# A change to a kernel

A Trainium2 kernel in raw Bass. Each change is traced through the code before it is run; then its result is given, and at the end why.

## The inputs

From the reference program:

~~~python
kernel_name = 'mk_xattn_ffn_d1_seqx_r4_ab06d1'
~~~

The reference program's inputs, by name, type and shape:

~~~text
x: float32 [4, 1024, 256]
ctx_1024: float32 [4, 64, 256]
mask_Bx1xSxS2_ik1: int32 [4, 1, 1024, 64]
L0_xattn_Wq: float32 [256, 256]
L0_xattn_bq: float32 [256]
L0_xattn_Wk: float32 [256, 16]
L0_xattn_bk: float32 [16]
L0_xattn_Wv: float32 [256, 16]
L0_xattn_bv: float32 [16]
L0_xattn_Wo: float32 [256, 256]
L0_xattn_bo: float32 [256]
L0_ffn_mix_kernel: float32 [3, 256]
L0_ffn_W1: float32 [9, 256, 64]
L0_ffn_b1: float32 [9, 64]
L0_ffn_W2: float32 [9, 64, 256]
L0_ffn_b2: float32 [9, 256]
L0_ffn_Wo1: float32 [256, 64]
L0_ffn_bo1: float32 [64]
L0_ffn_Wo2: float32 [64, 9]
L0_ffn_bo2: float32 [9]
L0_ffn_gamma: float32 [256]
L0_ffn_beta: float32 [256]
~~~

## The kernel

This version passes the check below. Parts that the changes do not touch are left out, as marked.

~~~python
from contextlib import ExitStack
import numpy as np
import concourse.bass as bass
from concourse import mybir
F32 = mybir.dt.float32
F32R = mybir.dt.float32r
BF16 = mybir.dt.bfloat16
I32 = mybir.dt.int32
ALU = mybir.AluOpType
ACT = mybir.ActivationFunctionType
AX = mybir.AxisListType
P = 128
B, S, D = 4, 1024, 256
SK = 64
H, DK = 16, 16
NPATH, DM = 9, 64
CH = 512
NJ = S // CH
NT = CH // P
KD = D // P
NPAIR = H // 2
NM = 5
EPS = 1e-5
# ... lines 24 to 62 left out
def layer_program(nc, x, ctx, mask, Wq, bq, Wk, bk, Wv, bv, Wo, bo, mixk, W1, b1, W2, b2,
                  Wo1, bo1, Wo2, bo2, gamma, beta, consts, out):
    with ExitStack() as stack:
        def sb(name, shape, dt=F32):
            return stack.enter_context(nc.sbuf_tensor(name, shape, dt))
        def sem(name):
            return stack.enter_context(nc.semaphore(name))
# ... lines 70 to 72 left out
        wqh, wql = sb("wqh", [P, KD, D], F32R), sb("wql", [P, KD, D], F32R)
        w1h, w1l = sb("w1h", [P, KD, NM * P], F32R), sb("w1l", [P, KD, NM * P], F32R)
        w2h, w2l = sb("w2h", [P, NM, D], F32R), sb("w2l", [P, NM, D], F32R)
        wo = sb("wo", [P, KD, D])
        wo2 = sb("wo2", [P, NPATH])
# ... lines 78 to 80 left out
        bqs = sb("bqs", [P, KD])
        bks = sb("bks", [P, 1])
        bvs = sb("bvs", [P, DK])
        bos, gms, bts = sb("bos", [P, D]), sb("gms", [P, D]), sb("bts", [P, D])
        b1s = sb("b1s", [P, NM])
        bo2s = sb("bo2s", [P, NPATH])
# ... lines 87 to 90 left out
        krep = sb("krep", [P, B, SK])
        vall = sb("vall", [P, B, DK])
        kmx = sb("kmx", [P, 4 * SK], F32R)
# ... lines 94 to 100 stand in the diff
        mb = sb("mb", [P, NT, 2, SK], BF16)
        mT = sb("mT", [P, NJ, CH], BF16)
        ln1 = ln_buffers("1")
        ln2 = ln_buffers("2")
        ln3 = ln_buffers("3")
        xh1 = sb("xh1", [P, NT, D])
        xTh, xTl = sb("xTh", [P, KD, CH], F32R), sb("xTl", [P, KD, CH], F32R)
        q = sb("q", [P, KD, CH])
        qr = sb("qr", [P, KD, CH], F32R)
        mx = sb("mx", [P, NT, H])
        nm = sb("nm", [P, NT, 4, 2 * H], BF16)
        nmT = sb("nmT", [P, CH], BF16)
        e = sb("e", [P, NPAIR, CH])
        ctx_in = e[0:SK, 0:2, :].rearrange("p a (b d) -> p (a b) d", d=D)
# ... lines 115 to 117 left out
        osb = sb("osb", [P, KD, CH])
        x1 = sb("x1", [P, NJ, NT, D])
        xh2 = sb("xh2", [P, NJ, NT, D])
# ... lines 121 to 124 left out
        hs = sb("hs", [P, NM, CH])
# ... lines 126 to 130 left out
        w1_32 = hs_flat[:, 0:KD * NM * P].rearrange("p (c n) -> p c n", c=KD)
        w2_32 = hs_flat[:, KD * NM * P:KD * NM * P + NM * D].rearrange("p (m n) -> p m n", m=NM)
# ... lines 133 to 135 left out
        oh = sb("oh", [P, NT, DM], BF16)
        x1b = sb("x1b", [P, NJ, NT, D])
        xh2f = sb("xh2f", [P, NT, D])
        y = sb("y", [P, NT, D])
        bc32 = y[:, 0, :].rearrange("p (c n) -> p c n", c=KD)
        ps = stack.enter_context(nc.psum_tensor("ps", [P, 8, CH], F32))
        ident = cst[:, C_ID:C_ID + P]
        ident_b = cst[:, C_IB:C_IB + P // 2].bitcast(BF16)
        mask_ident = cst[:, C_MI:C_MI + CH // 2].bitcast(BF16)
        max_rows = cst[:, C_SM:C_SM + 2 * SK].bitcast(BF16)
        def bf16_bank(bank):
            return ps[:, bank, 0:CH // 2].bitcast(BF16)
# ... lines 148 to 153 left out
        s_bc32, s_bcr = sem("spread_constants_loaded"), sem("spread_constants_rounded")
        s_init = sem("memsets_done")
        s_wqh, s_wql, s_w1h, s_w1l = sem("wq_hi"), sem("wq_lo"), sem("w1_hi"), sem("w1_lo")
# ... lines 157 to 167 stand in the diff
        s_mTp, s_mT = sem("maskT_in_psum"), sem("maskT_copied")
        s_xTp, s_xTh, s_xTl = sem("xT_in_psum"), sem("xT_hi"), sem("xT_lo")
        s_qp, s_q, s_qr = sem("q_in_psum"), sem("q_copied"), sem("q_rounded")
        s_sn, s_mx = sem("scores_for_max"), sem("max_taken")
# ... lines 172 to 178 left out
        s_x2p, s_x2T = sem("x2T_in_psum"), sem("x2T_copied")
        s_early1, s_early2, s_early, s_earlyh = sem("early_one_term"), sem("early_two_terms"), sem("early_mixed"), sem("early_hi")
# ... lines 181 to 193 left out
        def at(b, per_row, n):
            return b * per_row + n
# ... lines 196 to 198 left out
        SPREAD_BANKS = (0, 1, 4, 5)
        def quarter(g):
            return slice(32 * g, 32 * g + 32)
# ... lines 202 to 208 stand in the diff
        LAST_GROUPS = ((0, 1), (2,), (3,))
        BEFORE_TAIL = NJ * (B - 1)
        TAIL_LN = (ln3, ln2)
        NFA, NFV, NU = NM, NM + 3, 2 * NM + 3
        class Path:
            def __init__(self, filled, read_by_act, read_by_dve, hi_done, lo_done):
                self.s_f, self.s_fa, self.s_fv, self.s_hh, self.s_hl = filled, read_by_act, read_by_dve, hi_done, lo_done
            def filled(self, b, j, use):
                return self.count(b, j, NU, self.uses.index(use) + 1)
            def read_by_act(self, b, j, n):
                return self.count(b, j, NFA, n)
            def read_by_dve(self, b, j, n):
                return self.first + self.count(b, j, NFV, n)
        class Usual(Path):
# ... lines 223 to 226 left out
            def count(self, b, j, per, n):
                return at(b, NJ * per, j * per + n)
# ... lines 229 to 243 left out
        class Last(Path):
            uses = ["h4", "h0", "h1", "gate", "h2", "h3", "rep0", "rep1", "rep2", "rep3", "rep4", "w2a", "w2b", "w2c"]
            banks = {"h4": 4, "h0": 0, "h1": 1, "h2": 2, "h3": 3, "gate": 5, "rep0": 0, "rep1": 1, "rep2": 2, "rep3": 3,
# ... lines 247 to 249 left out
            def count(self, b, j, per, n):
                return n
# ... lines 252 to 265 left out
        usual, last = Usual(s_f, s_fa, s_fv, s_hh, s_hl), Last(s_lf, s_lfa, s_lfv, s_lhh, s_lhl)
# ... lines 267 to 272 left out
        def _(sp):
# ... lines 274 to 279 left out
            def next_inputs(b, j):
# ... lines 281 to 284 left out
                sp.dma_start(xin[:, j], xr[:, b + 1, j]).then_inc(s_x[j], 16)
# ... lines 286 to 331 left out
        def _(pe):
# ... lines 333 to 361 left out
            def mask_transposed(b, j, mask_bank):
                pe.wait_ge(s_mb, at(b, NJ, j + 1))
                if mask_bank == 2:
                    pe.wait_ge(s_mx, at(b, NJ * NT, j * NT))
# ... lines 366 to 370 left out
            def t1(b, j, bank, mask_bank=2):
# ... lines 372 to 380 left out
                pe.wait_ge(s_qr, at(b, NJ, j))
                for c in range(KD):
                    if bank == 0:
                        pe.wait_ge(s_x2T, at(b, NJ * KD, (j - 2) * KD + c + 1))
                    for k in range(NT):
                        mm = nc.tensor.transpose(ps[:, bank + c, k * P:(k + 1) * P], xh1[:, k, c * P:(c + 1) * P], ident)
# ... lines 387 to 389 left out
            def wq(b, j, bank, first_f=False):
# ... lines 391 to 393 left out
                elif bank == 0:
                    pe.wait_ge(s_x2T, at(b, NJ * KD, (j - 1) * KD))
                for m in range(KD):
                    ms = slice(m * P, (m + 1) * P)
                    two_pass(ps[:, bank + m, :], (lambda k: wqh[:, k, ms], lambda k: wql[:, k, ms]), lambda k: xTh[:, k, :])
                    third_pass(ps[:, bank + m, :], lambda k: wqh[:, k, ms], lambda k: xTl[:, k, :]).then_inc(s_qp, 1)
            def scores_for_max(b, j, k, banks):
                if k == 0:
# ... lines 402 to 417 stand in the diff
                for m in range(KD):
                    for a in range(2):
                        r = half_rows(a)
                        mm = nc.tensor.matmul(ps[:, bank + a, m * 256:(m + 1) * 256], qr[r, m, ks], kmx[r, :],
                                              start=False, stop=(m == KD - 1))
                mm.then_inc(s_sn, 1)
# ... lines 424 to 430 left out
            def scores_transposed(b, j, t, front):
                if t == 0:
# ... lines 433 to 438 left out
                    pe.wait_ge(s_mx, at(b, NJ * NT, (j + 1) * NT))
                for g in range(4):
                    if t and g % 2 == 0:
                        pe.wait_ge(s_e, at(b, NJ * 4, j * 4 + g // 2 + 1))
                    nc.tensor.matmul(ps[:, 2 + g, :], kst[quarter(g), :], q[quarter(g), t, :], start=True, stop=False)
                for g in (0, 2, 1, 3):
                    r = half_rows(g // 2)
                    nc.tensor.matmul(ps[:, 2 + g, :], mask_ident[r, 0:P], mT[r, j, :], start=False, stop=False)
                if t == 0:
                    pe.wait_ge(s_nT, at(b, NJ, j + 1))
                for g in range(4):
                    nc.tensor.matmul(ps[:, 2 + g, :], max_rows[quarter(g), t * P:(t + 1) * P], nmT[quarter(g), :],
                                     start=False, stop=True).then_inc(s_st, 1)
            def pv(b, j, front, f):
                pe.wait_ge(s_km, at(b, 3, 3))
                if front and f:
# ... lines 455 to 466 stand in the diff
                                              e[:, p, k * P:(k + 1) * P], start=(p == 0), stop=(p == NPAIR - 1))
                mm.then_inc(s_dn, 1)
            def spread(b, j):
                pe.wait_ge(s_rd, at(b, NJ, j + 1))
                pe.wait_ge(s_osb, at(b, NJ, j + 1))
                for c in range(KD):
                    for k in range(NT):
                        mm = nc.tensor.matmul(ps[:, SPREAD_BANKS[k], c * P:(c + 1) * P], bc[quarter(k), c, :],
                                              rDs[quarter(k), :], start=True, stop=True)
                mm.then_inc(s_bc, 1)
            def project_out(b, j, tiles):
                pe.wait_ge(s_oT, at(b, 2 * NJ, 2 * j + tiles[0] // 2 + 1))
                for k in tiles:
                    for c in range(KD):
                        mm = nc.tensor.matmul(ps[:, k // 2, (k % 2) * D:(k % 2 + 1) * D], osb[:, c, k * P:(k + 1) * P],
# ... lines 482 to 490 left out
            def take_slot(b, j, use, L):
                if L is last:
                    if use == "h4":
                        pe.wait_ge(s_x2T, at(b, NJ * KD, NJ * KD))
# ... lines 495 to 515 left out
            def w1(b, j, m, L=usual):
# ... lines 517 to 521 left out
                third_pass(o, lambda k: w1h[:, k, ms], lambda k: xml[:, k, js]).then_inc(L.s_f, 1)
# ... lines 523 to 544 left out
            def w2_product(b, j, k, terms, L=usual):
# ... lines 546 to 551 left out
                for m in range(NM):
                    r = rows_of(m)
                    if terms == "hi":
                        if k == 0:
                            pe.wait_ge(L.s_hh, L.count(b, j, NM, m + 1))
                        nc.tensor.matmul(o, L.hi(m, r)[:, ks], w2h[0:r, m, :], start=(m == 0), stop=False)
                        nc.tensor.matmul(o, L.hi(m, r)[:, ks], w2l[0:r, m, :], start=False, stop=False)
                    else:
                        if k == 0:
                            pe.wait_ge(L.s_hl, L.first + L.count(b, j, NM, m + 1))
                        mm = nc.tensor.matmul(o, L.lo(m, r)[:, ks], w2h[0:r, m, :], start=False, stop=(m == NM - 1))
                if k == L.w2[group][-1] and terms == "lo":
                    mm.then_inc(L.s_f, 1)
            def w2_tiles(b, j, tiles, L=usual):
                for k in tiles:
                    w2_product(b, j, k, "hi", L)
                    w2_product(b, j, k, "lo", L)
            def step(n, front, f, after, late=None):
                banks = banks_for_max(n, f)
# ... lines 571 to 576 stand in the diff
                    scores_transposed(*n, 1, front)
                if f:
                    w1(*f, 0)
                    w1(*f, 4)
                if n and not late:
                    scores_transposed(*n, 1, front)
                if front and not late and n != (0, 0):
                    wq(*front, fb)
                if not n:
                    values()
# ... lines 587 to 599 stand in the diff
                    t1(*after, 6, 1)
                if n:
                    spread(*n)
                if f:
                    rep(*f, 1)
                    if front:
                        scores_for_max(*front, 0, banks)
# ... lines 607 to 613 stand in the diff
                    wq(*after, fb)
                if n:
                    project_out(*n, (0, 1))
                if f:
                    rep(*f, 3)
                    if front:
                        scores_for_max(*front, 2, banks)
# ... lines 621 to 623 left out
                if f and front:
                    scores_for_max(*front, 3, banks)
                if f and front:
                    w2_tiles(*f, (0, 1, 2, 3))
                elif f:
# ... lines 629 to 685 left out
        def _(act):
# ... lines 687 to 698 left out
            def split_ffn_weights():
                act.wait_ge(s_wf, 16 * WF_LOADS)
                nc.scalar.activation(w1h[:, :, :], w1_32, ACT.Copy).then_inc(s_w1h, 1)
                nc.scalar.activation(w2h[:, 0:4, :], w2_32[:, 0:4, :], ACT.Copy)
                r = DM + NPATH
                nc.scalar.activation(w2h[0:r, 4, :], w2_32[0:r, 4, :], ACT.Copy).then_inc(s_w2h, 1)
# ... lines 705 to 707 left out
            def copies_t1(b, j, bank, first=False, mask_bank=2):
# ... lines 709 to 711 left out
                act.wait_ge(s_qp, at(b, NJ * KD, j * KD))
                for c in range(KD):
                    act.wait_ge(s_xTp, at(b, NJ * KD, j * KD + c + 1))
                    nc.scalar.activation(xTh[:, c, :], ps[:, bank + c, :], ACT.Copy).then_inc(s_xTh, 1)
                if first:
                    mask_copy(b, j, mask_bank)
            def q_copy(b, j, bank):
                if (b, j) == (0, 0):
                    act.wait_ge(s_bq, 16)
                act.wait_ge(s_st, at(b, NJ * NPAIR, j * NPAIR))
# ... lines 722 to 727 stand in the diff
                nc.scalar.activation(nmT[:, :], bf16_bank(bank), ACT.Copy).then_inc(s_nT, 1)
            def softmax_exp(b, j, half):
                act.wait_ge(s_dn, at(b, NJ, j))
                for i in (2 * half, 2 * half + 1):
                    act.wait_ge(s_st, at(b, NJ * NPAIR, j * NPAIR + 2 * i + 2))
                    bank = 2 + 2 * (i % 2)
                    nc.scalar.activation(e[:, 2 * i:2 * i + 2, :], ps[:, bank:bank + 2, :], ACT.Exp).then_inc(s_e, 1)
            def pv_copy(b, j):
                act.wait_ge(s_o, at(b, NJ, j + 1))
                act.wait_ge(s_wo, at(b, 2 * NJ, 2 * j))
                nc.scalar.activation(osb[:, :, :], ps[:, 0:2, :], ACT.Copy).then_inc(s_osb, 1)
            def copy_t2(b, j, bank=0):
                act.wait_ge(s_xm, at(b, NJ * KD, 0))
                for c in range(KD):
                    act.wait_ge(s_x2p, at(b, NJ * KD, j * KD + c + 1))
                    nc.scalar.activation(x2T[:, c, 1 + j * CH:1 + (j + 1) * CH], ps[:, bank + c, :], ACT.Copy).then_inc(s_x2T, 1)
            def layernorm1_apply(b, j):
                act.wait_ge(s_xTp, at(b, NJ * KD, j * KD))
                act.wait_ge(s_ln1b, at(b, NJ, j + 1))
                for k in range(NT // 2 if (b, j) == (0, 0) else NT):
                    a = nc.scalar.activation(xh1[:, k, :], xin[:, j, k, :], ACT.Identity,
                                             bias=ln1[5][:, k:k + 1], scale=ln1[7][:, k:k + 1])
                a.then_inc(s_ln1, 1)
            def layernorm2_apply(b, j):
                act.wait_ge(s_ln2b, at(b, NJ, j + 1))
                for k in range(NT):
                    a = nc.scalar.activation(xh2[:, j, k, :], x1[:, j, k, :], ACT.Identity,
                                             bias=ln2[5][:, k:k + 1], scale=ln2[7][:, k:k + 1])
                a.then_inc(s_ln2, 1)
            def mixed_hi(b, j):
                for c in range(KD):
                    act.wait_ge(s_xm, at(b, NJ * KD, j * KD + c + 1))
                    nc.scalar.activation(xmh[:, c, j * CH:(j + 1) * CH], xm[:, c, :], ACT.Copy).then_inc(s_xmh, 1)
            def early_mixed_hi(b):
                for c in range(KD):
                    act.wait_ge(s_early, at(b, KD, c + 1))
                    nc.scalar.activation(xmh[:, c, 0:CH - 1], xm[:, c, 0:CH - 1], ACT.Copy).then_inc(s_earlyh, 1)
            def hidden(b, j, m, L=usual):
                act.wait_ge(L.s_f, L.filled(b, j, f"h{m}"))
                bank = L.bank(j, f"h{m}")
                if L is not last and m == 0:
                    act.wait_ge(s_hl, 1 + at(b, NJ * NM, j * NM))
                if m == 4:
                    if L is last:
                        act.wait_ge(s_dn, at(b, NJ, NJ))
                        act.wait_ge(s_f, usual.filled(b, 0, "gate"))
                    nc.scalar.activation(thT[DM:, :], ps[DM:, bank, :], ACT.Tanh, bias=b1s[DM:, 4:5]).then_inc(s_th, 1)
                    nc.scalar.activation(L.h(4, slice(0, DM)), ps[0:DM, bank, :], ACT.Identity,
                                         bias=b1s[0:DM, 4:5]).then_inc(L.s_fa, 1)
                else:
                    nc.scalar.activation(L.h(m), ps[:, bank, :], ACT.Identity, bias=b1s[:, m:m + 1]).then_inc(L.s_fa, 1)
            def keep_xh2(b, j):
                act.wait_ge(s_yg, 1 + at(b, NJ, j))
                nc.scalar.activation(xh2f[:, :, :], xh2[:, j], ACT.Copy).then_inc(s_xh2f, 1)
            def selected_hi(b, j, m, L=usual):
                act.wait_ge(L.s_fv, L.read_by_dve(b, j, m + 2))
# ... lines 784 to 804 stand in the diff
                    if front:
                        q_copy(*front, 0 if f else 6)
                if f:
# ... lines 808 to 816 left out
                if f:
                    hidden(*f, 2)
                    hidden(*f, 3)
                    keep_xh2(*f)
                    for m in range(NM):
# ... lines 822 to 827 stand in the diff
                    copies_t1(*after, 6, False, 1)
                if f:
                    layernorm2_apply(*n)
# ... lines 831 to 846 left out
            act.wait_ge(s_w1l, 1)
            act.wait_ge(s_w2l, 1)
            act.wait_ge(s_ones, 1)
# ... lines 850 to 874 left out
            for i, half in enumerate(HALVES):
                act.wait_ge(s_tb, i + 1)
                for k in half:
                    a = nc.scalar.activation(xh2f[:, k, :], xh2f[:, k, :], ACT.Identity,
                                             bias=ln3[5][:, k:k + 1], scale=ln3[7][:, k:k + 1])
                a.then_inc(s_tn, 1)
        @block.vector
        def _(dve):
# ... lines 883 to 896 left out
            def keys():
                dve.wait_ge(s_setup_pe, 2)
                v.tensor_scalar(krep[:, :, :], ps[:, 4, 0:B * SK].rearrange("p (b s) -> p b s", b=B), bks[:, 0:1],
                                float(DK) ** -0.5, ALU.add, ALU.mult).then_inc(s_setup_v, 1)
            def values():
                dve.wait_ge(s_setup_pe, 3)
                v.tensor_tensor(vall[:, :, :], ps[:, 1, 0:B * DK].rearrange("p (b d) -> p b d", b=B),
                                bvs[:, :].rearrange("p (b d) -> p b d", b=1).broadcast_to([P, B, DK]),
                                ALU.add).then_inc(s_setup_v, 1)
            def wq_lo():
                dve.wait_ge(s_wqh, 1)
                v.tensor_tensor(wql[:, :, :], wq32, wqh[:, :, :].bitcast(F32), ALU.subtract).then_inc(s_wql, 1)
            def first_layernorm1_upper():
                dve.wait_ge(s_ln1b, 1)
                for k in range(NT // 2, NT):
                    a = v.tensor_scalar(xh1[:, k, :], xin[:, 0, k, :], ln1[7][:, k:k + 1], ln1[5][:, k:k + 1], ALU.mult, ALU.add)
                a.then_inc(s_ln1d, 1)
            def layernorm2_apply(b, j):
                dve.wait_ge(s_ln2b, at(b, NJ, j + 1))
# ... lines 916 to 931 stand in the diff
                    a = v.scalar_tensor_tensor(out=x(k), in0=x(k), scalar=TAIL_LN[i // 2][3][:, k:k + 1], in1=gms[:, :],
                                               op0=ALU.subtract, op1=ALU.mult)
                a.then_inc(s_lyg, 1)
            def plus_x1(dst, x, x1_beta, i):
# ... lines 936 to 938 left out
                for k in HALVES[i % 2]:
                    a = v.scalar_tensor_tensor(out=dst[:, k, :], in0=x(k), scalar=TAIL_LN[i // 2][7][:, k:k + 1],
                                               in1=x1_beta[:, k, :], op0=ALU.mult, op1=ALU.add)
                return a
            def row_stats(src, ln, tiles):
                for k in tiles:
                    a = v.bn_stats(ln[0][:, k].rearrange("p a c -> p (a c)"), src(k))
# ... lines 946 to 963 stand in the diff
            def normalise(dst, src, ln, s_r, s_done, count, tiles=range(NT)):
                dve.wait_ge(s_r, count)
                for k in tiles:
                    a = v.tensor_scalar(dst(k), src(k), ln[3][:, k:k + 1], ln[7][:, k:k + 1], ALU.subtract, ALU.mult)
                a.then_inc(s_done, 1)
# ... lines 969 to 975 stand in the diff
                                0, MASKED, ALU.is_equal, ALU.mult).then_inc(s_mb, 1)
            def x_lo(b, j, bank):
                dve.wait_ge(s_qp, at(b, NJ * KD, j * KD))
                for c in range(KD):
                    dve.wait_ge(s_xTh, at(b, NJ * KD, j * KD + c + 1))
                    a = v.tensor_tensor(xTl[:, c, :], ps[:, bank + c, :], xTh[:, c, :].bitcast(F32), ALU.subtract)
                a.then_inc(s_xTl, 1)
            def q_round(b, j):
                for m in range(KD):
                    dve.wait_ge(s_q, at(b, NJ * KD, j * KD + m + 1))
                    a = v.tensor_copy(qr[:, m, :], q[:, m, :])
# ... lines 987 to 993 stand in the diff
            def split_max(b, j):
                dve.wait_ge(s_mx, at(b, NJ * NT, (j + 1) * NT))
                maxima = mx[:, :, :].rearrange("p k (r h) -> p k r h", r=1).broadcast_to([P, NT, 4, H])
                v.tensor_copy(nm[:, :, :, 0:H], maxima).then_inc(s_nmh, 1)
                dve.wait_ge(s_nmh, at(b, NJ, j + 1))
                v.tensor_tensor(nm[:, :, :, H:2 * H], maxima, nm[:, :, :, 0:H], ALU.subtract).then_inc(s_nm, 1)
            def invert(b, j):
                dve.wait_ge(s_dn, at(b, NJ, j + 1))
                v.reciprocal(rD[:, :], ps[:, 2, 0:P]).then_inc(s_inv, 1)
# ... lines 1003 to 1006 left out
                v.scalar_tensor_tensor(out=rDs[:, :], in0=rDs[:, :].bitcast(F32), scalar=cst[:, C_LO:C_LO + 1], in1=rD[:, :],
                                       op0=ALU.mult, op1=ALU.add).then_inc(s_rd, 1)
            def attn_normalise(b, j):
                dve.wait_ge(s_bc, at(b, NJ, j + 1))
                dve.wait_ge(s_osb, at(b, NJ, j + 1))
                for half in range(2):
                    h, banks = slice(2 * half * P, 2 * (half + 1) * P), slice(SPREAD_BANKS[2 * half], SPREAD_BANKS[2 * half] + 2)
                    o = osb[:, :, h].rearrange("p c (k t) -> p k c t", k=2)
                    v.tensor_tensor(o, o, ps[:, banks, 0:KD * P].rearrange("p k (c t) -> p k c t", c=KD),
                                    ALU.mult).then_inc(s_oT, 1)
            def x1_stats(b, j, half):
# ... lines 1018 to 1021 left out
                v.tensor_tensor(x1[:, j, h, :], ps[:, half, :].rearrange("p (k d) -> p k d", d=D), x1[:, j, h, :],
                                ALU.add).then_inc(s_x1, 1)
# ... lines 1024 to 1033 stand in the diff
                        dve.wait_ge(s_xml, at(b, NJ * KD, 0))
                    else:
                        dve.wait_ge(s_xml, at(b, NJ * KD, (j - 1) * KD + c + 1))
                        dve.wait_ge(s_xmh, at(b, NJ * KD, (j - 1) * KD + c + 1))
                    v.tensor_scalar(xm[:, c, m], x2T[:, c, t:t + last], mks[:, 0, c:c + 1], None, ALU.mult).then_inc(sems[0], 1)
                    dve.wait_ge(sems[0], n)
                    v.scalar_tensor_tensor(out=xm[:, c, m], in0=x2T[:, c, t + 1:t + 1 + last], scalar=mks[:, 1, c:c + 1],
                                           in1=xm[:, c, m], op0=ALU.mult, op1=ALU.add).then_inc(sems[1], 1)
                    dve.wait_ge(sems[1], n)
                    v.scalar_tensor_tensor(out=xm[:, c, m], in0=x2T[:, c, t + 2:t + 2 + last], scalar=mks[:, 2, c:c + 1],
# ... lines 1044 to 1051 stand in the diff
                v.tensor_tensor(edge[:, :, :], x2T[:, :, CH - 1:CH + 2], mks[:, :, :].rearrange("p t c -> p c t"),
                                ALU.mult).then_inc(s_edge, 1)
                dve.wait_ge(s_edge, b + 1)
                v.tensor_reduce(xm[:, :, col], edge[:, :, :], AX.X, ALU.add).then_inc(s_xm, KD)
# ... lines 1056 to 1059 left out
                v.tensor_tensor(xml[:, :, col], xm[:, :, col], xmh[:, :, col].bitcast(F32), ALU.subtract).then_inc(s_xml, KD)
            def mixed_lo(b, j):
                for c in range(KD):
                    dve.wait_ge(s_xmh, at(b, NJ * KD, j * KD + c + 1))
                    js = slice(j * CH, (j + 1) * CH)
                    v.tensor_tensor(xml[:, c, js], xm[:, c, :], xmh[:, c, js].bitcast(F32), ALU.subtract).then_inc(s_xml, 1)
            def argmax(b, j, L=usual):
# ... lines 1067 to 1069 left out
                scores, found = [ps[:, bank, i * NT * NPATH:(i + 1) * NT * NPATH].rearrange("p (k n) -> p k n", n=NPATH)
                                 for i in range(2)]
                v.tensor_tensor(scores, scores, bo2s[:, :].rearrange("p (k n) -> p k n", k=1).broadcast_to([P, NT, NPATH]),
                                ALU.add).then_inc(s_gsum, 1)
# ... lines 1074 to 1081 left out
                v.tensor_tensor(found, found, iota, ALU.mult).then_inc(s_gcand, 1)
# ... lines 1083 to 1085 left out
                v.tensor_tensor(oh[:, :, 0:NPATH], iota, per_tile(gidx), ALU.is_equal).then_inc(s_oh, 1)
            def select(b, j, m, L=usual):
# ... lines 1088 to 1090 left out
                v.tensor_tensor(L.selected(m, r), L.h(m, slice(0, r)), ps[0:r, L.bank(j, f"rep{m}"), :],
                                ALU.mult).then_inc(L.s_fv, 1)
            def last_selected_lo(b, j, m):
                r = rows_of(m)
                dve.wait_ge(s_lhh, m + 1)
                v.tensor_tensor(last.lo(m, r), last.selected(m, r), last.hi(m, r).bitcast(F32), ALU.subtract).then_inc(s_lhl, 1)
            def residual(b, j, group, L=usual):
                c = at(b, NJ, j + 1)
                if group == 0 and L is not last:
                    dve.wait_ge(s_xh2f, c)
                use, tiles = ("w2a", "w2b", "w2c")[group], L.w2[group]
                dve.wait_ge(L.s_f, L.filled(b, j, use))
                k, n = tiles[0], len(tiles)
                product = ps[:, L.bank(j, use), 0:n * D].rearrange("p (k d) -> p k d", d=D)
                x = xh2f[:, k:k + n, :] if L is not last else xh2[:, 1, k:k + n, :]
                v.tensor_tensor(x if L is not last else product, x, product, ALU.add).then_inc(L.s_fv, 1)
            def residual_row_stats(b, j, group, L=usual):
                dve.wait_ge(L.s_fv, L.read_by_dve(b, j, NFV - 1 + group))
                row_stats(L.x, TAIL_LN[L is last], L.w2[group]).then_inc(s_ln3s, 1)
            def residual_stats(b, j, half):
# ... lines 1111 to 1117 stand in the diff
                dve.wait_ge(s_ln3s, 2 * BEFORE_TAIL + stats)
                for k in tiles:
                    a = v.bn_aggr(ln[1][:, k, 0:2], ln[0][:, k].rearrange("p a c -> p (a c)"))
                a.then_inc(s_ln3p, 1)
                dve.wait_ge(s_ln3p, BEFORE_TAIL + i + 1)
                v.tensor_scalar(ln[3][:, t], ln[1][:, t, 0], sign, None, ALU.mult)
                v.tensor_scalar(ln[6][:, t], ln[1][:, t, 1], EPS, None, ALU.add).then_inc(s_ln3v, 1)
            def layernorm3_apply(b, j):
                c = at(b, NJ, j + 1)
                normalise(lambda k: xh2f[:, k, :], lambda k: xh2f[:, k, :], ln3, s_ln3r, s_ln3, c)
            def step(n, front, f, after, late=None):
# ... lines 1129 to 1146 stand in the diff
                if f:
                    argmax(*f)
# ... lines 1149 to 1155 stand in the diff
                    x_lo(*after, 6)
                if n:
                    attn_normalise(*n)
                if f:
                    select(*f, 1)
                    select(*f, 2)
                    if front:
                        take_max(*front, 0, banks)
                        take_max(*front, 1, banks)
                    select(*f, 3)
                    select(*f, 4)
                    if front:
                        take_max(*front, 2, banks)
                    if n:
                        x1_stats(*n, 0)
                        x1_stats(*n, 1)
                    if front:
# ... lines 1173 to 1182 stand in the diff
                if f:
                    residual(*f, 0)
# ... lines 1185 to 1198 left out
                elif n and front:
# ... lines 1200 to 1222 left out
            v.memset(e[DM:, 4, :], 1.0).then_inc(s_lones, 1)
# ... lines 1224 to 1242 left out
            plus_x1(last_y, last.x, x1[:, 1], 2).then_inc(s_lyo, 1)
            times_gamma(last.x, 3)
            plus_x1(last_y, last.x, x1[:, 1], 3).then_inc(s_lyo, 1)
        @block.gpsimd
        def _(pool):
# ... lines 1248 to 1253 left out
            def operands(b):
                pool.wait_ge(s_st, at(b, NJ * NPAIR, 0))
                g.tensor_tensor(kmx[:, :].rearrange("p (h s) -> p h s", h=4), krep[:, bass.ds(b, 1), :].broadcast_to([P, 4, SK]),
                                cst[:, C_D4:C_D4 + 4 * SK].rearrange("p (h s) -> p h s", h=4), ALU.mult).then_inc(s_km, 1)
                g.tensor_tensor(kst[:, :].rearrange("p (h s) -> p h s", h=2), krep[:, bass.ds(b, 1), :].broadcast_to([P, 2, SK]),
                                cst[:, C_D2:C_D2 + 2 * SK].rearrange("p (h s) -> p h s", h=2), ALU.mult).then_inc(s_km, 1)
            def value_operand(b):
# ... lines 1261 to 1263 left out
                g.tensor_tensor(vd[:, :].rearrange("p (h d) -> p h d", h=2), vall[:, bass.ds(b, 1), :].broadcast_to([P, 2, DK]),
                                cst[:, C_VM:C_VM + 32].rearrange("p (h d) -> p h d", h=2), ALU.mult).then_inc(s_km, 1)
            def rstd(ln, s_v, s_r, c):
                pool.wait_ge(s_v, c)
                g.tensor_tensor(ln[7][:, :], ln[6][:, :], halfneg[:, :], ALU.pow).then_inc(s_r, 1)
            def rstd1(b, j):
                c = at(b, NJ, j + 1)
                rstd(ln1, s_ln1v, s_ln1r, c)
                pool.wait_ge(s_ln1r, c)
                g.tensor_tensor(ln1[5][:, :], ln1[3][:, :], ln1[7][:, :], ALU.mult).then_inc(s_ln1b, 1)
            def rstd2(b, j):
                c = at(b, NJ, j + 1)
# ... lines 1276 to 1281 stand in the diff
                pool.wait_ge(s_x[j], at(b, 16, 16))
                for k in range(NT):
                    a = g.tensor_tensor(x1[:, j, k], xin[:, j, k], bos[:, :], ALU.add)
                a.then_inc(s_xb, 1)
            def last_x1_beta():
                pool.wait_ge(s_ln2, B * NJ)
                for k in range(NT):
                    a = g.tensor_tensor(x1[:, 1, k], x1[:, 1, k], bts[:, :], ALU.add)
                a.then_inc(s_lx1b, 1)
            def add_beta(b, j):
                pool.wait_ge(s_yo, at(b, NJ, j))
                for k in range(NT):
                    a = g.tensor_tensor(x1b[:, j, k], x1[:, j, k], bts[:, :], ALU.add)
                a.then_inc(s_x1b, 1)
            def mixed_lo(b, j):
                for c in range(KD):
                    pool.wait_ge(s_xmh, at(b, NJ * KD, j * KD + c + 1))
                    js = slice(j * CH, (j + 1) * CH)
                    g.tensor_tensor(xml[:, c, js], xm[:, c, :], xmh[:, c, js].bitcast(F32), ALU.subtract).then_inc(s_xml, 1)
            def early_mixed_lo(b):
                for c in range(KD):
                    pool.wait_ge(s_earlyh, at(b, KD, c + 1))
                    js = slice(0, CH - 1)
                    g.tensor_tensor(xml[:, c, js], xm[:, c, js], xmh[:, c, js].bitcast(F32), ALU.subtract).then_inc(s_earlyl, 1)
# ... lines 1306 to 1317 left out
            def tail_rstd(i):
                t = slice(HALVES[i % 2][0], HALVES[i % 2][-1] + 1)
                pool.wait_ge(s_ln3v, BEFORE_TAIL + i + 1)
                g.tensor_tensor(TAIL_LN[i // 2][7][:, t], TAIL_LN[i // 2][6][:, t], halfneg[:, t], ALU.pow).then_inc(s_ln3r, 1)
            def tail_bias(i):
                t = slice(HALVES[i][0], HALVES[i][-1] + 1)
                pool.wait_ge(s_ln3r, BEFORE_TAIL + i + 1)
                g.tensor_tensor(ln3[5][:, t], ln3[3][:, t], ln3[7][:, t], ALU.mult).then_inc(s_tb, 1)
# ... lines 1326 to 1337 left out
            def selected_lo(b, j, m, L=usual):
                pool.wait_ge(L.s_hh, L.count(b, j, NM, m + 1))
                r = rows_of(m)
                g.tensor_tensor(L.lo(m, r), L.selected(m, r), L.hi(m, r).bitcast(F32), ALU.subtract).then_inc(L.s_hl, 1)
            def step(n, front, f, after, next_f):
# ... lines 1343 to 1360 left out
                        pool.wait_ge(s_wo_in, 32)
                    add_bo(*front, next_f)
# ... lines 1363 to 1370 stand in the diff
                    rstd(ln3, s_ln3v, s_ln3r, at(f[0], NJ, f[1] + 1))
                if f:
# ... lines 1373 to 1419 left out
~~~

## The check

Each version is built for the chip and then run in the instruction-level simulator with its race detector on. The run must end, and the outputs must be finite and agree with the reference within bounds. A version can fail by a data race, a semaphore race, a deadlock, NaN or inf, wrong values, a read of memory that it has not written, or a refusal by the build. The simulator fills memory that was never written with NaN and refuses most reads of bytes that still belong to an earlier tile.

## Change 1, to the kernel above

~~~diff
--- before.py
+++ after.py
@@ -94,7 +94,7 @@
         kst = sb("kst", [P, 2 * SK])
         vd = sb("vd", [P, 2 * DK])
         def ln_buffers(n):
-            return (sb(f"st{n}", [P, NT, 2, 3]), sb(f"su{n}", [P, NT, 3]), sb(f"dm{n}", [P, NT]), sb(f"mu{n}", [P, NT]),
+            return (sb(f"st{n}", [P, NT, 2, 3]), sb(f"su{n}", [P, NT, 2]), sb(f"dm{n}", [P, NT]), sb(f"mu{n}", [P, NT]),
                     sb(f"va{n}", [P, NT]), sb(f"vb{n}", [P, NT]), sb(f"ve{n}", [P, NT]), sb(f"rs{n}", [P, NT]))
         xin = sb("xin", [P, NJ, NT, D])
         min_ = sb("min_", [P, NJ, NT, SK], I32)
@@ -157,11 +157,11 @@
         s_w2h, s_w2l, s_ones = sem("w2_hi"), sem("w2_lo"), sem("b2_selector_ones")
         s_setup_pe, s_setup_v = sem("setup_products"), sem("setup_copies")
         s_km = sem("score_operands_built")
-        s_ln1s, s_ln1h, s_ln1p = sem("ln1_stats"), sem("ln1_halves"), sem("ln1_var_parts")
+        s_ln1s, s_ln1p = sem("ln1_stats"), sem("ln1_mean_and_var")
         s_ln1v, s_ln1r, s_ln1b, s_ln1 = sem("ln1_var"), sem("ln1_rstd"), sem("ln1_bias"), sem("ln1_done")
-        s_ln2s, s_ln2h, s_ln2p = sem("ln2_stats"), sem("ln2_halves"), sem("ln2_var_parts")
+        s_ln2s, s_ln2p = sem("ln2_stats"), sem("ln2_mean_and_var")
         s_ln2v, s_ln2r, s_ln2b, s_ln2 = sem("ln2_var"), sem("ln2_rstd"), sem("ln2_bias"), sem("ln2_done")
-        s_ln3s, s_ln3h, s_ln3p = sem("ln3_stats"), sem("ln3_halves"), sem("ln3_var_parts")
+        s_ln3s, s_ln3p = sem("ln3_stats"), sem("ln3_mean_and_var")
         s_ln3v, s_ln3r, s_ln3 = sem("ln3_var"), sem("ln3_rstd"), sem("ln3_done")
         s_ln1d = sem("first_ln1_upper_tiles")
         s_mb, s_xb = sem("mask_bias"), sem("x_plus_bo")
@@ -202,7 +202,7 @@
         def half_rows(a):
             return slice(64 * a, 64 * a + 64)
         def banks_for_max(n, f):
-            return (6, 2) if n and not f else (2, 4)
+            return (2, 4, 2, 4) if f or not n else ((0, 0, 6, 6) if n == (0, 0) else (0, 6, 6, 2))
         def row_broadcast(vec, n, parts=P):
             return vec.rearrange("(o n) -> o n", o=1).broadcast_to([parts, n])
         HALVES = ((0, 1), (2, 3))
@@ -402,16 +402,19 @@
                     pe.wait_ge(s_qr, at(b, NJ, j + 1))
                     pe.wait_ge(s_km, at(b, 3, 1))
                     pe.wait_ge(s_mT, at(b, NJ, j + 1))
-                if banks[k % 2] == 2 and k < 2:
+                bank = banks[k]
+                if bank in banks[:k]:
+                    taken = k - banks[:k][::-1].index(bank)
+                    pe.wait_ge(s_mx, at(b, NJ * NT, j * NT + taken))
+                elif bank == 0:
+                    pe.wait_ge(s_x2T, at(b, NJ * KD, j * KD) // 2 - 1)
+                elif bank == 2:
                     pe.wait_ge(s_rd, at(b, NJ, j))
-                if banks[k % 2] == 4 and k < 2:
+                elif bank == 4:
                     pe.wait_ge(s_oT, at(b, 2 * NJ, 2 * j))
-                if banks[k % 2] == 6 and k < 2:
+                elif bank == 6:
                     pe.wait_ge(s_q, at(b, NJ * KD, (j + 1) * KD))
-                if k >= 2:
-                    pe.wait_ge(s_mx, at(b, NJ * NT, j * NT + k - 1))
                 ks = slice(k * P, (k + 1) * P)
-                bank = banks[k % 2]
                 for a in range(2):
                     r = half_rows(a)
                     nc.tensor.matmul(ps[:, bank + a, :], mT[r, j, ks], mask_ident[r, :], start=True, stop=False)
@@ -455,12 +458,15 @@
                     pe.wait_ge(s_q, at(b, NJ * KD, (j + 2) * KD))
                 else:
                     pe.wait_ge(s_x2T, at(b, NJ * KD, j * KD))
+                if front and not f:
+                    pe.wait_ge(s_mx, at(front[0], NJ * NT, front[1] * NT) + banks_for_max((b, j), f).count(0))
                 for half in range(2):
                     pe.wait_ge(s_e, at(b, NJ * 4, j * 4 + 2 * half + 2))
                     for p in range(4):
                         mm = nc.tensor.matmul(ps[32 * p:32 * p + 32, half, :], vd[:, :], e[:, 4 * half + p, :],
                                               start=True, stop=True)
                 mm.then_inc(s_o, 1)
+            def denominators(b, j):
                 for p in range(NPAIR):
                     for k in range(NT):
                         mm = nc.tensor.matmul(ps[32 * k:32 * k + 32, 2, 0:P], cst[:, C_E + 32 * p:C_E + 32 * p + 32],
@@ -571,6 +577,8 @@
                 fb = 0 if f else 6
                 if n:
                     scores_transposed(*n, 0, front)
+                if n == (0, 0):
+                    scores_for_max(*front, 0, banks)
                 if late:
                     wq(*front, fb, f)
                     t2(*late, 6 if f else 0)
@@ -587,13 +595,27 @@
                 if f:
                     w1(*f, 1)
                     gate(*f)
+                if n == (0, 0):
+                    scores_for_max(*front, 1, banks)
+                elif n and not f:
+                    scores_for_max(*front, 0, banks)
                 if n:
                     pv(*n, front, f)
+                if n == (0, 0):
+                    scores_for_max(*front, 2, banks)
+                elif n and not f:
+                    scores_for_max(*front, 1, banks)
+                if n:
+                    denominators(*n)
+                if n == (0, 0):
+                    scores_for_max(*front, 3, banks)
+                elif n and not f:
+                    scores_for_max(*front, 2, banks)
                 if f:
                     rep(*f, 0)
                     w1(*f, 2)
                     w1(*f, 3)
-                elif front:
+                elif not n:
                     scores_for_max(*front, 0, banks)
                     scores_for_max(*front, 1, banks)
                 if not n:
@@ -607,7 +629,9 @@
                     rep(*f, 2)
                     if front:
                         scores_for_max(*front, 1, banks)
-                elif front:
+                elif n and n != (0, 0):
+                    scores_for_max(*front, 3, banks)
+                elif not n:
                     scores_for_max(*front, 2, banks)
                     scores_for_max(*front, 3, banks)
                 if not n:
@@ -722,6 +746,12 @@
                 for m in range(KD):
                     act.wait_ge(s_qp, at(b, NJ * KD, j * KD + m + 1))
                     nc.scalar.activation(q[:, m, :], ps[:, bank + m, :], ACT.Identity, bias=bqs[:, m:m + 1]).then_inc(s_q, 1)
+            def q_round(b, j, bank):
+                act.wait_ge(s_sn, at(b, NJ * NT, j * NT))
+                for m in range(KD):
+                    act.wait_ge(s_qp, at(b, NJ * KD, j * KD + m + 1))
+                    a = nc.scalar.activation(qr[:, m, :], ps[:, bank + m, :], ACT.Identity, bias=bqs[:, m:m + 1])
+                a.then_inc(s_qr, 1)
             def maxima(b, j, bank):
                 act.wait_ge(s_nTp, at(b, NJ, j + 1))
                 act.wait_ge(s_st, at(b, NJ * NPAIR, j * NPAIR))
@@ -784,21 +814,23 @@
                 r = rows_of(m)
                 nc.scalar.activation(L.hi(m, r), L.selected(m, r), ACT.Copy).then_inc(L.s_hh, 1)
             def step(n, front, f, after, late=None):
+                if n == (0, 0):
+                    q_round(*front, 6)
                 if n:
                     softmax_exp(*n, 0)
                 if late and f:
                     copy_t2(*late, 6)
                     softmax_exp(*n, 1)
-                    q_copy(*front, 0)
                 elif late:
+                    q_round(*front, 6)
                     copy_t2(*late)
                     softmax_exp(*n, 1)
                     q_copy(*front, 6)
                 if f:
                     hidden(*f, 0)
                     hidden(*f, 4)
-                if n and n == (0, 0):
-                    split_ffn_weights()
+                if late and f:
+                    q_copy(*front, 0)
                 if not late:
                     if n:
                         softmax_exp(*n, 1)
@@ -822,6 +854,8 @@
                         selected_hi(*f, m)
                 if after and not f:
                     layernorm1_apply(*after)
+                if n == (0, 0):
+                    split_ffn_weights()
                 if late and not f:
                     early_mixed_hi(n[0])
                 if not n:
@@ -916,16 +950,6 @@
                 for k in range(NT):
                     a = v.tensor_scalar(xh2[:, j, k, :], x1[:, j, k, :], ln2[7][:, k:k + 1], ln2[5][:, k:k + 1], ALU.mult, ALU.add)
                 a.then_inc(s_ln2, 1)
-            def ffn_weights_lo():
-                dve.wait_ge(s_w1h, 1)
-                v.tensor_tensor(w1l[:, :, :], w1_32, w1h[:, :, :].bitcast(F32), ALU.subtract).then_inc(s_w1l, 1)
-                dve.wait_ge(s_w2h, 1)
-                v.tensor_tensor(w2l[:, 0:4, :], w2_32[:, 0:4, :], w2h[:, 0:4, :].bitcast(F32), ALU.subtract)
-                r = DM + NPATH
-                v.tensor_tensor(w2l[0:r, 4, :], w2_32[0:r, 4, :], w2h[0:r, 4, :].bitcast(F32),
-                                ALU.subtract).then_inc(s_w2l, 1)
-                dve.wait_ge(s_w2l, 1)
-                v.memset(hs[DM:, 4, :], 1.0).then_inc(s_ones, 1)
             def times_gamma(x, i):
                 dve.wait_ge(s_ln3v, BEFORE_TAIL + i + 1)
                 for k in HALVES[i % 2]:
@@ -946,18 +970,14 @@
                 return a
             def variance(ln, sems, count, stats_count, sign=1.0, tiles=range(NT)):
                 t = slice(tiles[0], tiles[-1] + 1)
-                st = ln[0][:, t]
-                su, dm, mu, va, vb, ve = [buffer[:, t] for buffer in ln[1:7]]
-                s_stats, s_halves, s_parts, s_var = sems
+                s_stats, s_parts, s_var = sems
                 dve.wait_ge(s_stats, stats_count)
-                v.tensor_tensor(su, st[:, :, 0, :], st[:, :, 1, :], ALU.add)
-                v.tensor_tensor(dm, st[:, :, 0, 1], st[:, :, 1, 1], ALU.subtract).then_inc(s_halves, 1)
-                dve.wait_ge(s_halves, count)
-                v.tensor_scalar(mu, su[:, :, 1], 0.5 * sign, None, ALU.mult)
-                v.tensor_scalar(va, su[:, :, 2], 1.0 / D, EPS, ALU.mult, ALU.add)
-                v.scalar_tensor_tensor(out=vb, in0=dm, scalar=0.25, in1=dm, op0=ALU.mult, op1=ALU.mult).then_inc(s_parts, 1)
+                for k in tiles:
+                    a = v.bn_aggr(ln[1][:, k, :], ln[0][:, k].rearrange("p a c -> p (a c)"))
+                a.then_inc(s_parts, 1)
                 dve.wait_ge(s_parts, count)
-                v.tensor_tensor(ve, va, vb, ALU.add).then_inc(s_var, 1)
+                v.tensor_scalar(ln[3][:, t], ln[1][:, t, 0], sign, None, ALU.mult)
+                v.tensor_scalar(ln[6][:, t], ln[1][:, t, 1], EPS, None, ALU.add).then_inc(s_var, 1)
             def stats(src, ln, sems, count, sign=1.0):
                 row_stats(src, ln, range(NT)).then_inc(sems[0], 1)
                 variance(ln, sems, count, count, sign)
@@ -969,7 +989,7 @@
             def layernorm1_stats(b, j):
                 c = at(b, NJ, j + 1)
                 dve.wait_ge(s_x[j], at(b, 16, 16))
-                stats(lambda k: xin[:, j, k, :], ln1, (s_ln1s, s_ln1h, s_ln1p, s_ln1v), c, -1.0)
+                stats(lambda k: xin[:, j, k, :], ln1, (s_ln1s, s_ln1p, s_ln1v), c, -1.0)
                 dve.wait_ge(s_m[j], at(b, 16, 16))
                 dve.wait_ge(s_mTp, at(b, NJ, j))
                 v.tensor_scalar(mb[:, :, :, :], min_[:, j].rearrange("p k (a s) -> p k a s", a=1).broadcast_to([P, NT, 2, SK]),
@@ -987,7 +1007,7 @@
                 a.then_inc(s_qr, 1)
             def take_max(b, j, k, banks):
                 dve.wait_ge(s_sn, at(b, NJ * NT, j * NT + k + 1))
-                bank = banks[k % 2]
+                bank = banks[k]
                 v.tensor_reduce(mx[:, k, :].rearrange("p (a h) -> p a h", a=2),
                                 ps[:, bank:bank + 2, :].rearrange("p a (h s) -> p a h s", s=SK),
                                 AX.X, ALU.max).then_inc(s_mx, 1)
@@ -1024,10 +1044,10 @@
                 dve.wait_ge(s_x1, at(b, 2 * NJ, 2 * j + half + 1))
                 row_stats(lambda k: x1[:, j, k, :], ln2, (2 * half, 2 * half + 1)).then_inc(s_ln2s, 1)
                 if half:
-                    variance(ln2, (s_ln2s, s_ln2h, s_ln2p, s_ln2v), c, 2 * c, -1.0)
-            def mix(b, j, last, sems):
-                dve.wait_ge(s_x2T, at(b, NJ * KD, (j + 1) * KD))
-                for c in range(KD):
+                    variance(ln2, (s_ln2s, s_ln2p, s_ln2v), c, 2 * c, -1.0)
+            def mix(b, j, last, sems, columns=range(KD)):
+                for c in columns:
+                    dve.wait_ge(s_x2T, at(b, NJ * KD, j * KD + c + 1))
                     n = at(b, KD, c + 1)
                     t, m = j * CH, slice(0, last)
                     if j == 0:
@@ -1044,8 +1064,8 @@
                                            in1=xm[:, c, m], op0=ALU.mult, op1=ALU.add).then_inc(sems[2], 1)
             def second_mix(b):
                 mix(b, 1, CH, (s_mix1, s_mix2, s_xm))
-            def early_mix(b):
-                mix(b, 0, CH - 1, (s_early1, s_early2, s_early))
+            def early_mix(b, columns=range(KD)):
+                mix(b, 0, CH - 1, (s_early1, s_early2, s_early), columns)
             def last_column(b):
                 col = slice(CH - 1, CH)
                 dve.wait_ge(s_x2T, at(b, NJ * KD, NJ * KD))
@@ -1111,7 +1131,7 @@
                 c = at(b, NJ, j + 1)
                 residual_row_stats(b, j, half)
                 if half:
-                    variance(ln3, (s_ln3s, s_ln3h, s_ln3p, s_ln3v), c, 2 * c)
+                    variance(ln3, (s_ln3s, s_ln3p, s_ln3v), c, 2 * c)
             def tail_variance(i, stats, sign=1.0):
                 ln, tiles = TAIL_LN[i // 2], HALVES[i % 2]
                 t = slice(tiles[0], tiles[-1] + 1)
@@ -1129,18 +1149,23 @@
                 banks = banks_for_max(n, f)
                 if after:
                     layernorm1_stats(*after)
-                if n and n == (0, 0):
-                    ffn_weights_lo()
                 if late and f:
                     last_column(late[0])
                 elif late:
                     dve.wait_ge(s_wf, 16 * WF_LOADS)
-                    early_mix(late[0])
+                    early_mix(late[0], (0,))
+                    take_max(*front, 0, banks)
+                    early_mix(late[0], (1,))
+                    take_max(*front, 1, banks)
+                elif n == (0, 0):
+                    take_max(*front, 0, banks)
+                    take_max(*front, 1, banks)
+                    take_max(*front, 2, banks)
                 if f and f[1] == 0:
                     second_mix(f[0])
                 if f and n[1] == NJ - 1:
                     early_mix(n[0])
-                if front:
+                if front and (f or not n):
                     q_round(*front)
                 if not n:
                     values()
@@ -1149,7 +1174,7 @@
                     select(*f, 0)
                 if n:
                     invert(*n)
-                if front and not f:
+                if not n:
                     take_max(*front, 0, banks)
                     take_max(*front, 1, banks)
                 if not n:
@@ -1173,10 +1198,10 @@
                         take_max(*front, 3, banks)
                         split_max(*front)
                 else:
-                    if front:
+                    if n != (0, 0):
                         take_max(*front, 2, banks)
-                        take_max(*front, 3, banks)
-                        split_max(*front)
+                    take_max(*front, 3, banks)
+                    split_max(*front)
                     if n:
                         x1_stats(*n, 0)
                         x1_stats(*n, 1)
@@ -1276,6 +1301,18 @@
                 rstd(ln2, s_ln2v, s_ln2r, c)
                 pool.wait_ge(s_ln2r, c)
                 g.tensor_tensor(ln2[5][:, :], ln2[3][:, :], ln2[7][:, :], ALU.mult).then_inc(s_ln2b, 1)
+            def ffn_weights_lo():
+                pool.wait_ge(s_w1h, 1)
+                g.tensor_tensor(w1l[:, :, :], w1_32, w1h[:, :, :].bitcast(F32), ALU.subtract).then_inc(s_w1l, 1)
+            def ffn_second_weights_lo():
+                pool.wait_ge(s_w2h, 1)
+                g.tensor_tensor(w2l[:, 0:4, :], w2_32[:, 0:4, :], w2h[:, 0:4, :].bitcast(F32), ALU.subtract)
+                r = DM + NPATH
+                g.tensor_tensor(w2l[0:r, 4, :], w2_32[0:r, 4, :], w2h[0:r, 4, :].bitcast(F32),
+                                ALU.subtract).then_inc(s_w2l, 1)
+                pool.wait_ge(s_w2l, 1)
+                g.memset(hs[DM:, 4, :], 1.0).then_inc(s_ones, 1)
+                pool.wait_ge(s_ones, 1)
             def add_bo(b, j, f):
                 if f:
                     pool.wait_ge(s_x1b, at(f[0], NJ, f[1] + 1))
@@ -1363,8 +1400,12 @@
                 if f:
                     for m in range(NM):
                         selected_lo(*f, m)
+                if n == (0, 0):
+                    ffn_weights_lo()
                 if n:
                     rstd2(*n)
+                if n == (0, 0):
+                    ffn_second_weights_lo()
                 if not front and f:
                     last_x1_beta()
                 if f:
~~~

### Trace

1. Diff in order.
- `ln_buffers`: `su` goes from `[P, NT, 3]` to `[P, NT, 2]`.
- Semaphores: `s_ln*h` are removed and `s_ln*p` renamed.
- `banks_for_max`: returns four banks, (2,4,2,4), (0,0,6,6) or (0,6,6,2).
- `scores_for_max`: new per-bank waits on `s_mx`, `s_x2T`, `s_rd`, `s_oT`, `s_q`.
- `pv`: extra `s_mx` wait; `denominators` is split off (bank 2).
- PE `step`: the scores move earlier in the two steps that have n and no f.
- ACT: `q_round` writes `qr` and increments `s_qr`; `q_copy` and `split_ffn_weights` move.
- DVE: `ffn_weights_lo` is removed; `variance` uses `bn_aggr`; `take_max` uses `banks[k]`; `mix` takes `columns`; the `take_max` calls move.
- Pool: `ffn_weights_lo` and `ffn_second_weights_lo` are added.

2. Variance. Does the smaller `su` still fit? `bn_aggr(ln[1][:, k, :], ...)` writes two values, and `tail_variance` writes `0:2`. Then `ln[3]` is sign times mean and `ln[6]` is variance plus EPS. The last aggregate increments `s_parts`, and `dve.wait_ge(s_parts, count)` precedes the reads. Pool takes `ln[6]` after `s_v`, and `ln[3]` after `s_r`, which follows. The printed uses name neither `ln[2]` nor `ln[4]`. `ln[5]` is written by Pool in `rstd1`/`rstd2` before ACT's reads, behind `s_ln1b`/`s_ln2b`. All three `stats`/`variance` callers pass three semaphores. The numbers and order hold.

3. Which steps run? The driving calls are left out, but the branches fix the arguments:
- S0: n None, front (0,0).
- S1: n (0,0), front (0,1), no f. `wq` is skipped by `n != (0, 0)`, having been done as `wq(*after, fb)` in S0 on bank 6.
- S2: n (0,1), front (1,0), late (0,0), no f. The `elif late` code reads `late[0]` and mixes j=0.

From S3 on f exists, and the banks are (2,4,2,4) as before.

4. S1, banks (0,0,6,6).
- k=0: `s_x2T` wait is at(0,4,2)//2-1 = 2//2-1 = 0. No `x2T` copy has yet used bank 0, so zero is enough for that user.
- k=1: `banks[:1]` is (0), taken = 1, so `s_mx >= 4+1`, after `take_max` 0.
- k=2: bank 6 waits `s_q >= 4`, the second q copy.
- k=3: taken = 3, so `s_mx >= 7`.

`pv` waits `s_mx >= 4 + count(0) = 6`, both uses of banks 0 and 1 taken. DVE takes 0, 1 and 2 before `invert`, and PE issues k=2 before `denominators`, so there is no cycle there. `take_max` 3 follows `invert`, and PE's k=3 follows `denominators`. `q_copy` for k=2 sits after `softmax_exp(*n, 1)`, whose scores PE issued before `pv`. This step runs through.

5. `s_qr` from two engines: can the increments mix? DVE makes the first in S0. ACT's in S1 waits `s_sn >= 4`, which PE reaches only after `s_qr >= 1`. In S2 ACT waits `s_sn >= 8`, after `s_qr >= 2`. DVE's next, in S3, waits on `s_q` copies that ACT issues after its own `q_round`. Each value has one producer.

6. S2, banks (0,6,6,2), front (1,0). k=0 writes `ps[:, bank + a, :]` for a = 0, 1, so both banks 0 and 1. Who used those last? PE runs `wq(*front, fb, f)` on 6, then `t2(*late, 6 if f else 0)`, hence bank 0. The body of `t2` is left out, but ACT's `copy_t2(*late)` reads `ps[:, bank + c, :]`: bank 0 for c=0 with `s_x2T` becoming 1, then bank 1 for c=1 with `s_x2T` becoming 2. Freeing both banks therefore needs value 2.

The new wait is `pe.wait_ge(s_x2T, at(b, NJ * KD, j * KD) // 2 - 1)`. With b=1, j=0: at = 4, 4//2 = 2, minus 1 = 1. It passes when bank 0 has been copied and the bank 1 copy may still be outstanding. The count really starts from zero: `copy_t2` for (0,0) waits `s_x2p` at 1 and 2, and no earlier step has a late.

7. Does another wait cover the second copy? ACT order in S2 is: `softmax_exp(*n, 0)`, `q_round`, `copy_t2` c=0, c=1, `softmax_exp(*n, 1)`, `q_copy`. PE waits between `t2` and the a=1 matmul:
- `scores_transposed(*n, 1, front)` waits `s_e >= 5` and `>= 6`, both from half 0, before the copies.
- `s_qr >= 3` comes from `q_round`, before the copies.
- `s_km` comes from Pool, whose `operands` waits `s_st`, a PE count.
- `s_mT >= 3` is the mask of (1,0), copied in S1 with its `copies_t1`.
- `s_mx` is not waited on at k=0, as `banks[:0]` is empty.

`pv`, which does demand `s_x2T >= at(0,4,2) = 2`, is issued after k=0 in this step. Nothing orders ACT's read of bank 1 before PE's write `ps[:, 1, :]` with `start=True`. The Trainium skill's PSUM page says the chip does not arbitrate: a TensorE write and a ScalarE read of one bank and quadrant at once is a collision, whatever the addresses. The transposed-score products give the copy time, yet time is no ordering.

8. Rest of S2.
- k=1: bank 6 waits `s_q >= 6`; `q_copy` precedes any need for `pv`, so it is reachable.
- k=2: taken = 2, `s_mx >= 10`.
- k=3: bank 2 waits `s_rd >= 2`, after `invert` reads it.

DVE interleaves `early_mix` column 0, take 0, column 1, take 1. Column 1 waits `s_x2T >= 2`, which ACT supplies without DVE. No deadlock shows. Whether `t1(*after, 6)` waits for the maxima in bank 6 depends on left-out lines of `t1`.

9. FFN weights on Pool. All operands are in SBUF, legal for GPSIMD. `w1l` waits `s_w1h`, `w2l` waits `s_w2h`. The memset of `hs[DM:, 4, :]` overlays the tail of `w2_32`, and it waits `s_w2l`, which follows both reads and ACT's split. ACT splits after `layernorm1_apply`, whose bias comes from Pool's `rstd1`. The order of that call in Pool's `step` lies in left-out lines, so nothing is claimed.

10. Weighing. The fault of steps 6 and 7 is present on every schedule as a missing order: one increment is awaited where two banks need two. A happens-before detector should report PE's write of bank 1 against the ACT copy of `x2T` column 1. The data would often still be right, so wrong values rank below it. The forecast is a data race in PSUM in the step with n (0,1).

Verdict before the run: it fails with a data race (chance of passing: 6 in 100).

### Result

The version failed with a data race.

~~~text
PsumBankConflict: PSUM bank conflict (core 0): PE WRITE(ps) and the earlier Activation READ(ps) both use PSUM bank 1, partitions 0-31, and nothing orders them: the earlier instruction is Activation instruction #50 and engine PE is only synchronized with Activation instructions through #49.
Prior Instruction I-3015 : ACT Activation wait:S[x2T_in_psum]>=2 out=[dt.float32@x2T_set+1027:[[2052, 128], [1, 512]]] in=[dt.float32@ps_set+512:[[4096, 128], [1, 512]], 0, 1, 0] func=ActivationFunctionType.Copy  update:S[x2T_copied]++1
Current Instruction I-467 :  PE Matmult out=[dt.float32@ps_set+512:[[4096, 128], [1, 512]]] in=[dt.bfloat16@cst_set+162176:[[2516, 64], [1, 512]], dt.bfloat16@mT_set+65536:[[1024, 64], [1, 128]]] start_tensor_calc=True stop_tensor_calc=False tile_size=(64, 128) tile_position=(64, 0) 
~~~

## Trying a fix

Steps 6 and 7 found this: `s_x2T` is awaited at 1, so PE knows Activation through #49, while #50, the column 1 copy, may still be reading bank 1 when the a=1 product (I-467) writes it. The wait must supply 2 here and stay 0 for front (0,1).

~~~diff
--- before.py
+++ after.py
@@ -408,5 +408,5 @@
                     pe.wait_ge(s_mx, at(b, NJ * NT, j * NT + taken))
                 elif bank == 0:
-                    pe.wait_ge(s_x2T, at(b, NJ * KD, j * KD) // 2 - 1)
+                    pe.wait_ge(s_x2T, at(b, NJ * KD, (j - 1) * KD))
                 elif bank == 2:
                     pe.wait_ge(s_rd, at(b, NJ, j))
~~~

The new count is 0 for front (0,1) and 2 for front (1,0), so both copies are ordered before either bank is written. ACT makes both after `t2`, which PE issues earlier, and before anything that needs the new scores, so no cycle arises. No storage changes. The remaining risk is a fault later in the kernel that the stop at I-467 hid, such as Pool's weight split or left-out bank waits; it seems small. Chance of passing: 88 in 100.

The patched version passed the check.

The run confirms that awaiting both copies removes the reported conflict and that nothing behind it fails the check; the patched version was not run on a chip. The patch cures the fault. The wait for front (0,1) stays 0, so no order is added there. For front (1,0) it also holds back the a=0 mask product into bank 0, which PE issues just before I-467 and which needed only the column 0 copy.

## Why change 1 failed

The rule comes from the message: two engines may not use one PSUM bank on the same 32-partition quadrant without an order between them. Where ACT drains a pair of banks one at a time, the copy out of each bank has to be ordered before the first new write to that bank. Here one wait stands before the writes to both banks, so it has to count the last copy. Before the change `banks_for_max` gave (6, 2) in this step, so these products never touched bank 1.

A chip is at risk: the Trainium skill's PSUM page says that an overlapping TensorE write and ScalarE read of one bank and quadrant raises an error, and that the read mostly gets wrong data. The overlap itself was not run there.

The trace in hindsight. The forecast was right, by the right cause. Steps 6 and 7 decided it, and they hold: the wait recounts to 1 where 2 is needed, and the other printed PE waits before the a=1 product do not cover the second copy.

The step arguments in step 3 rested on left-out driving calls, and step 6 on the left-out body of `t2`; the message confirms the late copy with its `S[x2T_in_psum]>=2`. The doubt in step 8 about `t1` and bank 6, and that in step 9 about Pool's order, are settled for the simulator by the patched version, which keeps those lines.

To carry over. When a product is moved to a PSUM bank pair that another engine drains one bank at a time, recount the waits with real indices and check that each bank's last read is covered before that bank is written, the second bank's as well as the first's.
